# A change to a kernel

A Trainium2 kernel in raw Bass. Each change is traced through the code before it is run; then its result is given, and at the end why.

## The inputs

The reference program's inputs, by name, type and shape:

~~~text
x: float32 [2, 256, 256]
ctx_768: float32 [2, 4096, 192]
mask_BxS_bf1: bool [2, 256]
mask_BxS2_bf1: bool [2, 4096]
L0_xattn_Wq: float32 [256, 256]
L0_xattn_bq: float32 [256]
L0_xattn_Wk: float32 [192, 256]
L0_xattn_bk: float32 [256]
L0_xattn_Wv: float32 [192, 256]
L0_xattn_bv: float32 [256]
L0_xattn_Wo: float32 [256, 256]
L0_xattn_bo: float32 [256]
L0_attn_Uq: float32 [8, 32, 32]
L0_attn_Vq: float32 [8, 32, 32]
L0_attn_bq: float32 [8, 32]
L0_attn_Uk: float32 [8, 32, 32]
L0_attn_Vk: float32 [8, 32, 32]
L0_attn_bk: float32 [8, 32]
L0_attn_Uv: float32 [8, 32, 32]
L0_attn_Vv: float32 [8, 32, 32]
L0_attn_bv: float32 [8, 32]
L0_ffn_gate_w: float32 [16, 256]
L0_ffn_w1: float32 [16, 256, 128]
L0_ffn_w3: float32 [16, 256, 128]
L0_ffn_w2: float32 [16, 128, 256]
L1_xattn_Wq: float32 [256, 128]
L1_xattn_Wk: float32 [192, 128]
L1_xattn_Wv: float32 [192, 256]
L1_xattn_W_film_in: float32 [256, 512]
L1_xattn_b_film_in: float32 [512]
L1_xattn_W_film_out: float32 [256, 512]
L1_xattn_b_film_out: float32 [512]
L1_xattn_g_norm_in: float32 [256]
L1_xattn_b_norm_in: float32 [256]
L1_xattn_g_norm_out: float32 [256]
L1_xattn_b_norm_out: float32 [256]
L1_xattn_g_ffn: float32 [256]
L1_xattn_b_ffn: float32 [256]
L1_xattn_W1: float32 [256, 1024]
L1_xattn_b1: float32 [1024]
L1_xattn_W2: float32 [1024, 256]
L1_xattn_b2: float32 [256]
L1_xattn_log_dt: float32 [256]
L1_xattn_A_re: float32 [256, 64]
L1_xattn_A_im: float32 [256, 64]
L1_xattn_C_re: float32 [256, 64]
L1_xattn_C_im: float32 [256, 64]
L1_xattn_D_skip: float32 [256]
L1_xattn_mod_gate: float32 []
L1_attn_W_Q: float32 [8, 256, 32]
L1_attn_W_K: float32 [8, 256, 32]
L1_attn_W_V: float32 [8, 256, 32]
L1_attn_W_G: float32 [256, 256]
L1_attn_W_O: float32 [256, 256]
L1_attn_gn_weight: float32 [256]
L1_attn_gn_bias: float32 [256]
L1_ffn_W: float32 [32, 256, 256]
L1_ffn_b: float32 [32, 256]
L1_ffn_ids: int32 [8]
L1_ffn_weights: float32 [8]
~~~

## The kernel

This version passes the check below. Parts that the changes do not touch are left out, as marked.

~~~python
import math
import numpy as np
import concourse.bass as bass
from concourse import mybir
F32 = mybir.dt.float32
BF16 = mybir.dt.bfloat16
F32R = mybir.dt.float32r
I32 = mybir.dt.int32
U8 = mybir.dt.uint8
BYTES = {F32: 4, F32R: 4, BF16: 2, I32: 4, U8: 1}
ALU = mybir.AluOpType
ACT = mybir.ActivationFunctionType
AX = mybir.AxisListType
P = 128
# ... lines 15 to 17 left out
NB = 2
S = 256
# ... lines 20 to 34 left out
class Flag:
    def __init__(self, sem, base):
        self.sem, self.base, self.n = sem, base, 0
    def up(self, ins, by=1):
        self.n += by
        return ins.then_inc(self.sem, by)
    def at(self, n):
        return self.sem, self.base + n
# ... lines 43 to 45 left out
    def do(self, ins, flag=None):
        flag = flag or self.own
# ... lines 48 to 52 left out
    def then(self, ins, flag=None):
        self.do(ins, flag)
        self.wait()
def constants():
# ... lines 57 to 61 left out
    scale = base ** (pos / base_len)
# ... lines 63 to 66 left out
    for power in (1, -1):
        for f, s in ((np.cos, 1.0), (np.sin, sign)):
            t = np.repeat(f(angle) * scale ** power, 2, axis=0) * s
# ... lines 70 to 73 left out
def build(nc, ins, out):
# ... lines 75 to 78 left out
    def sb(name, shape, dt=F32):
        size = -(-math.prod(shape[1:]) * BYTES[dt] // 32) * 32
        spot[0] += size
        assert spot[0] <= END, (name, spot[0] - END)
        return nc.alloc_sbuf_tensor_at(name, shape, dt, offset=spot[0] - size)
    def phase_begins(at=None):
        marks.append(spot[0])
        spot[0] = spot[0] if at is None else at
        flags.append([])
    def phase_ends():
        nc.all_engine_barrier()
        spot[0] = marks.pop()
        idle.extend((f.sem, f.base + f.n) for f in flags.pop())
# ... lines 92 to 95 left out
    def flag(name):
        f = Flag(*idle.pop(0)) if idle else Flag(nc.alloc_semaphore(name), 0)
        flags[-1].append(f)
        return f
# ... lines 100 to 133 left out
        ident_made.up(pool.affine_select(out=ident[:, :], in_=ident[:, :], compare_op=ALU.not_equal, fill=1.0,
                                         base=0, pattern=[[-1, P]], channel_multiplier=1))
    run(start_pool, start_vector)
    def norm_stats(src):
        for i in range(NT):
            vec.do(dve.bn_stats(stats[:, i, :], src[:, i, :]))
# ... lines 140 to 144 left out
    def norm_apply(dst, src):
        dve.wait_ge(*ln_root.at(ln_var.n))
        vec.then(dve.reciprocal(rstd[:, :], rstd[:, :]))
        for i in range(NT):
            vec.do(dve.tensor_scalar(dst[:, i, :], src[:, i, :], mv[:, i, 0:1], rstd[:, i:i + 1],
                                     ALU.subtract, ALU.mult), ln_made)
    def norm_vector(dst, src):
        norm_stats(src)
        norm_apply(dst, src)
# ... lines 154 to 156 left out
    def turn_tensor(src, banks=(0, 1)):
        for kt in range(2):
            for i in range(NT):
                t = pe.transpose(bank[:, banks[kt], i * P:(i + 1) * P], src(i, kt), ident[:, :])
# ... lines 161 to 165 left out
    def project_tensor(srcT, w, bias, first_bank):
        for i in range(NT):
            for kt in range(2):
                t = pe.matmul(bank[:, first_bank + i, 0:D], srcT[:, kt, i * P:(i + 1) * P], w[:, kt, :],
                              start=(kt == 0), stop=(kt == 1 and bias is None))
            if bias is not None:
                t = pe.matmul(bank[:, first_bank + i, 0:D], ones[0:1, 0:P], bias, start=False, stop=True)
# ... lines 173 to 183 left out
    below = spot[0]
# ... lines 185 to 188 left out
    spot[0] = below
# ... lines 190 to 200 left out
    def s4_vector():
# ... lines 202 to 205 left out
        vec.then(dve.tensor_scalar(dt_n[:, :], dt_n[:, :], BIG, None, ALU.subtract))
# ... lines 207 to 220 left out
        for dst, src in zip(wch, (are, aim)):
            for t_ in range(2):
                wch_made.up(dve.tensor_scalar(dst[:, t_, :], src[:, t_, :], dt_p[:, t_:t_ + 1], 2.0 ** -HALVINGS,
# ... lines 224 to 230 left out
    def s4_tensor():
        pe.wait_ge(*wch_made.at(4))
        for k, src in enumerate(s4_src):
# ... lines 234 to 236 left out
            t = pe.transpose(bank[:, 7, k % 4 * P:(k % 4 + 1) * P], src[:, :, :].rearrange("p t n -> p (t n)"), ident[:, :])
            if k in (3, 5):
                s4_turned.up(t)
    def s4_scalar():
        for k, dst in enumerate(s4_dst):
# ... lines 242 to 244 left out
            s4T_made.up(act.copy(dst[:, :], bank[:, 7, k % 4 * P:(k % 4 + 1) * P]))
# ... lines 246 to 297 left out
    def load_key_parts(queue, p, a, q):
        cols = slice(q * 1024, (q + 1) * 1024)
# ... lines 300 to 315 left out
    def keys_sync():
# ... lines 317 to 321 left out
        for name, at, n in WEIGHTS:
# ... lines 323 to 339 left out
        for n in range(NBLK):
# ... lines 341 to 343 left out
            cols = slice(blk * BLK, (blk + 1) * BLK)
# ... lines 345 to 375 left out
    def keys_scalar():
# ... lines 377 to 379 left out
        act.preload_act_table(ACT.Identity)
# ... lines 381 to 394 left out
        def key_high(n, m):
# ... lines 396 to 398 left out
            if m < 2:
                kh_done.up(act.activation(kparts[n % 2][:, m, 0, :], bank[:, 2 + m, :], ACT.Identity, bias=bkc[:, m:m + 1]))
# ... lines 401 to 407 left out
        for n in range(NBLK):
# ... lines 409 to 422 left out
            if n == 8:
                act.preload_act_table(ACT.Exp)
# ... lines 425 to 444 left out
    def keys_vector():
        s4 = s4_vector()
        def split_weights():
            dve.wait_ge(*w_high.at(1))
            w_low.up(dve.tensor_tensor(w1l[:, :], wraw1[:, :], w1h[:, :], ALU.subtract))
            dve.wait_ge(*w_high.at(2))
            w_low.up(dve.tensor_tensor(w2l[0:DCM, :], wraw2[0:DCM, :], w2h[0:DCM, :], ALU.subtract))
        def split_turned(n):
            j = n % 2
            dve.wait_ge(*c_high.at(2 * n + 1))
            c_low.up(dve.tensor_tensor(cl[j][:, :], bank[:, 0, :], ch[j][:, :], ALU.subtract))
            dve.wait_ge(*c_high.at(2 * n + 2))
            c_low.up(dve.tensor_tensor(c2[j][DCM:P, :], bank[0:DCM, 1, :], c2[j][0:DCM, :], ALU.subtract))
        def query(mt):
# ... lines 459 to 465 left out
            q_split.up(dve.tensor_tensor(qparts[:, mt, 1, :], qf[:, :], qparts[:, mt, 0, :], ALU.subtract))
        def key_low(n, m):
            dve.wait_ge(*kh_done.at(3 * n + m + 1))
            if m < 2:
                kl_done.up(dve.scalar_tensor_tensor(kparts[n % 2][:, m, 1, :], bank[:, 2 + m, :], bkc[:, m:m + 1],
                                                    kparts[n % 2][:, m, 0, :], ALU.add, ALU.subtract))
            else:
                kl_done.up(dve.tensor_tensor(kparts[n % 2][:, m, 1, :], bank[:, 2 + m, :], kparts[n % 2][:, m, 0, :],
                                             ALU.subtract))
# ... lines 475 to 512 left out
    def keys_tensor():
# ... lines 514 to 554 left out
        def first_max(n, where):
# ... lines 556 to 567 left out
            for a in range(2):
                rows = slice(HALF_P * a, HALF_P * a + NROW)
# ... lines 570 to 645 left out
    st_made, p_made, pv_made, oT_copied, den_made, o_done = (flag(n) for n in (
        "st_made", "p_made", "pv_made", "oT_copied", "den_made", "o_done"))
# ... lines 648 to 667 left out
    def powers_pool():
        pool.wait_ge(*rabs_made.at(1))
        def ts(dst, src, a, b):
            gps.then(pool.tensor_scalar(dst, src, a, b, ALU.mult, ALU.add))
        def tt(dst, a, b, op):
            gps.then(pool.tensor_tensor(dst, a, b, op))
        def cmul(outr, outi, ar, ai, br, bi, u, v):
            tt(u, ar, br, ALU.mult)
            tt(v, ai, bi, ALU.mult)
            tt(outr, u, v, ALU.subtract)
# ... lines 678 to 702 left out
        def keep(dst, src):
            gps.then(pool.tensor_tensor(dst, src.rearrange("p (q g) -> p q g", q=4),
# ... lines 705 to 718 left out
        def extend(pw, m, cur):
            zb = [q[:, :].rearrange("p (q a g) -> p q a g", q=4, a=1).to_broadcast([P, 4, min(m, LA // 4), 32]) for q in zz[cur]]
            for lo in range(0, m, LA // 4):
                n = min(m, LA // 4)
                cmul(pw[0][:, :, m + lo:m + lo + n, :], pw[1][:, :, m + lo:m + lo + n, :],
                     pw[0][:, :, lo:lo + n, :], pw[1][:, :, lo:lo + n, :],
# ... lines 725 to 741 left out
        at = place[p, "rows"]
# ... lines 743 to 753 left out
    def add_rows(p):
        at = place[p, "rows"]
        rows = slice(0, HALF_P + MAX_ROW + 1)
# ... lines 757 to 761 left out
    def heads_sync():
# ... lines 763 to 783 left out
        swaps = [(n, c, lo) for n, w in enumerate((LA, LB)) for lo in range(0, 4 * w * 32, SWAP_COLS) for c in range(2)]
        def swap_out(at):
            for n, c, lo in swaps[2 * at:2 * at + 2]:
                halves_out.up(sp.dma_start(swap_d[n][c][:, lo:lo + SWAP_COLS], half_of((Ap, Bp)[n], c)[:, lo:lo + SWAP_COLS]), 16)
        def swap_in(at):
            for n, c, lo in swaps[2 * at:2 * at + 2]:
                halves_in.up(sp.dma_start(half_of((Ap, Bp)[n], c)[:, lo:lo + SWAP_COLS], swap_d[n][1 - c][:, lo:lo + SWAP_COLS]), 16)
# ... lines 791 to 803 left out
    def heads_tensor():
        def max_step(p, u):
# ... lines 806 to 814 left out
            for a in range(2):
                rows = slice(HALF_P * a, HALF_P * a + NROW)
# ... lines 817 to 840 left out
        def scores(p, j):
# ... lines 842 to 848 left out
            for c in range(2):
                k0 = (2 * j + c) * P
                for a in range(2):
                    rows = slice(HALF_P * a, HALF_P * a + NROW)
# ... lines 853 to 923 left out
    def heads_scalar():
        def exps(p, u):
# ... lines 926 to 929 left out
            p_made.up(act.activation(pT[:, at % 8, :], bank[:, 4 + (at + 1) % 3, :], ACT.Exp))
# ... lines 931 to 1008 left out
    HA, DA = 8, 32
# ... lines 1010 to 1051 left out
    def expert_low(e):
        j = e % WB
        pool.wait_ge(*wh_split.at(2 * e + 1))
        wl_split.up(pool.tensor_tensor(w13p[j][:, 1, :, :, :], w13[j][:, :, :, :], w13p[j][:, 0, :, :, :], ALU.subtract))
        pool.wait_ge(*wh_split.at(2 * e + 2))
        wl_split.up(pool.tensor_tensor(w2p[j][:, 1, :], w2e[j][:, :], w2p[j][:, 0, :], ALU.subtract))
    FILM_ROWS = (slice(0, P), slice(P, DC))
# ... lines 1059 to 1086 left out
        flag(n) for n in ("mA_zero", "pick_made", "sA_scored", "mA_made", "mA_turned", "mT_made", "sT_made", "pA_made",
                          "oA_made", "oA_divided", "oA_turned", "xA_added"))
# ... lines 1089 to 1120 left out
    def low_tensor():
# ... lines 1122 to 1127 left out
        for k, c in enumerate("qkv"):
            pe.wait_ge(*U_turned.at(k + 1))
            for m in range(2):
                for h in range(4):
                    r = slice(h * DA, (h + 1) * DA)
# ... lines 1133 to 1136 left out
        for m in range(2):
            pe.wait_ge(*xT_made.at(5 + m))
            for k in range(2):
                for h in range(4):
                    r = slice(h * DA, (h + 1) * DA)
# ... lines 1142 to 1144 left out
        for i in range(NT):
            for m in range(2):
                for h in range(4):
                    r, at = slice(h * DA, (h + 1) * DA), (2 * i + m) * DA
# ... lines 1149 to 1151 left out
        def scores(i):
# ... lines 1153 to 1160 left out
            for m in range(2):
                for h in range(4):
                    r = slice(h * DA, (h + 1) * DA)
# ... lines 1164 to 1171 left out
        def key_scores(u):
# ... lines 1173 to 1178 left out
            q = slice(b * S, (b + 1) * S)
            for kc in range(2):
                for h in (h0, h0 + 1):
                    r = slice(h * DA, (h + 1) * DA)
                    pe.matmul(bank[:, 4 + h, kc * S:(kc + 1) * S], qk["k"][r, m, b * S + kc * P:b * S + (kc + 1) * P],
                              qk["q"][r, m, q], start=True, stop=False)
                for h in (h0, h0 + 1):
                    r = slice(h * DA, (h + 1) * DA)
                    t = pe.matmul(bank[:, 4 + h, kc * S:(kc + 1) * S], pick[r, m, :], mT[r, q], start=False, stop=True)
            sT_made.up(t)
        def weigh(b, m):
# ... lines 1190 to 1195 left out
            for kc in range(2):
                for to, row in ((m, 0), (2 + m, 1)):
                    for h in range(4):
                        r = slice(h * DA, (h + 1) * DA)
# ... lines 1200 to 1238 left out
    def low_scalar():
# ... lines 1240 to 1246 left out
        for k in range(2):
            act.wait_ge(*low_up.at(2 + k + 1))
            if k == 0:
                act.wait_ge(*lowb_in.at(48))
                act.wait_ge(*lowq_scaled.at(1))
                qk_made[1].up(act.activation(qk["q"][:, 1, :], bank[:, 6, :], ACT.Identity, bias=lowb[:, 0, 1:2],
                                          scale=float(DA) ** -0.5))
            else:
                qk_made[1].up(act.activation(qk["k"][:, 1, :], bank[:, 7, :], ACT.Identity, bias=lowb[:, 1, 1:2]))
# ... lines 1256 to 1264 left out
        def exps(u):
# ... lines 1266 to 1269 left out
            pA_made.up(act.activation(pA[u % 4][:, :, :, :].rearrange("p h k q -> p (h k q)"),
                                      bank[:, at:at + 2, :].rearrange("p h n -> p (h n)"), ACT.Exp))
# ... lines 1272 to 1365 left out
        def up(e):
            b0 = 2 * (e % 3)
            pe.wait_ge(*wh_split.at(2 * e + 1))
            pe.wait_ge(*wl_split.at(2 * e + 1))
            if e >= 3:
                pe.wait_ge(*hid_done.at(e - 2))
            for k in range(2):
                for n, (wp, xp) in enumerate(PRODUCTS):
                    for kt in range(2):
                        t = pe.matmul(bank[:, b0 + k, :], w13p[e % WB][:, wp, k, kt, :], xTp[:, xp, kt, :],
                                      start=(n == 0 and kt == 0), stop=(n == 2 and kt == 1))
            gu_made.up(t)
# ... lines 1378 to 1403 left out
    def moe_scalar():
# ... lines 1405 to 1415 left out
        for i in range(NT):
            prob_made.up(act.activation(prob[:, i, 0:NE], lg[:, i, :], ACT.Exp, bias=nm[:, i:i + 1], accum_out=den[:, i:i + 1]))
# ... lines 1418 to 1435 left out
    def moe_vector():
        norm_vector(xn, x)
        for kt in range(2):
            dve.wait_ge(*xh_split.at(kt + 1))
            xl_split.up(dve.tensor_tensor(xTp[:, 1, kt, :], bank[:, kt, :], xTp[:, 0, kt, :], ALU.subtract))
# ... lines 1441 to 1456 left out
        for i in range(NT):
            vec.do(dve.match_replace(rest[:, i, :], best[:, i, :], prob[:, i, :], 0.0))
        vec.then(dve.tensor_reduce(den[:, :], best[:, :, 0:TOP], AX.X, ALU.add))
        vec.do(dve.reciprocal(den[:, :], den[:, :]))
        vec.then(dve.tensor_tensor(weight[:, :, :], prob[:, :, 0:NE], rest[:, :, 0:NE], ALU.subtract))
# ... lines 1462 to 1469 left out
        def low(e):
            dve.wait_ge(*hh_split.at(e + 1))
            hl_split.up(dve.tensor_tensor(hidp[e % 3][:, 1, :], hid[e % 2][:, :], hidp[e % 3][:, 0, :], ALU.subtract))
# ... lines 1473 to 1493 left out
    H1, D1, KTOP = 4, 32, 32
# ... lines 1495 to 1536 left out
    def load_keys1(b, h, k):
        cols = slice(k * 1024, (k + 1) * 1024)
        r = slice(b * P + h * D1, b * P + (h + 1) * D1)
        for s, part in enumerate((0, 1, 0)):
            k1_in[h][k].up(sp.dma_start(K1s[h][s * D1:(s + 1) * D1, cols].bitcast(F32), k1_parts_d[r, part, cols]), 16)
        k1_in[h][k].up(sp.dma_start(K1s[h][MASK_ROW:NROW1, cols].bitcast(F32), mask_d[b:b + 1, cols]), 16)
    kst = xn[:, 0:2, :].rearrange("p i d -> p (i d)").rearrange("p (t b g) -> p t b g", t=2, b=LB)
    K_made, K_copied, K_stored = flag("K_made"), flag("K_copied"), flag("K_stored")
    def copy_kernel(n, i0, i1, k_bank):
        act.wait_ge(*K_made.at(n + 1))
        K_copied.up(act.copy(kst[:, i0 // 32, :, i0 % 32:i0 % 32 + i1 - i0].rearrange("p b g -> p g b"),
                             bank[:, k_bank, i0 * LB:i1 * LB].rearrange("p (g b) -> p g b", b=LB)))
    def prep_sync():
        wq1_in.up(sp.dma_start(wq1[:, :, :], halves("L1_xattn_Wq")), 16)
        for k in range(4):
            load_keys1(0, 0, k)
        for k, n in enumerate(("g_norm_in", "b_norm_in")):
            norm_in_in.up(sp.dma_start(norm_in[:, k, :], row("L1_xattn_" + n).to_broadcast([P, D])), 16)
        for h in range(1, H1):
            for k in range(4):
                load_keys1(0, h, k)
        sp.wait_ge(*xh_made1.at(2))
        for k, a in enumerate((xt_, xh_)):
            x_kept.up(sp.dma_start(xkeep_d[k], a[:, :, :]), 16)
    def prep_pool():
        qone_made.up(pool.memset(qs1[MASK_ROW:NROW1, :, :].bitcast(F32), 1.0))
        pool.wait_ge(*wq1_in.at(16))
        pool.wait_ge(*qone_made.at(1))
        wq3_made.up(pool.tensor_scalar(wq3[:, :, :, :], wq1[:, :, :].rearrange("p k (h a d) -> p (k h) a d", h=H1, a=1)
                                       .to_broadcast([P, 2 * H1, 3, D1]), 1.0, 0.0, ALU.mult, ALU.add))
        pool.wait_ge(*norm_in_in.at(32))
        pool.wait_ge(*wq3_made.at(1))
        pool.wait_ge(*ln_made.at(4 * 5))
        xh_made1.up(pool.tensor_tensor(xh_[:, :, :], xh_[:, :, :], norm_in[:, 0:1, :].to_broadcast([P, NT, D]), ALU.mult))
        pool.wait_ge(*xh_made1.at(1))
        xh_made1.up(pool.tensor_tensor(xh_[:, :, :], xh_[:, :, :], norm_in[:, 1:2, :].to_broadcast([P, NT, D]), ALU.add))
    def prep_tensor():
        for n in range(IN_LOW, 8):
            m = kernel_piece(n, K_BANK)
        K_made.up(m)
        pe.wait_ge(*ln_made.at(4 * 4))
        turn_tensor(tokens_of(xt_))
        for n in range(8, IN_PREP):
            m = kernel_piece(n, K_BANK - 1)
        K_made.up(m)
        pe.wait_ge(*wq3_made.at(1))
        pe.wait_ge(*xT_made.at(10))
    def query_product(h):
        for kt in range(2):
            t = pe.matmul(bank[0:MASK_ROW, 4 + h, :], wq3[:, kt * H1 + h, :, :].rearrange("p a d -> p (a d)"), xT[:, kt, :],
                          start=(kt == 0), stop=(kt == 1))
        q1_made.up(t)
    def query_high(h):
        act.wait_ge(*q1_made.at(h + 1))
        q1_high.up(act.activation(qs1[0:MASK_ROW, h:NB * H1:H1, :], bank[0:MASK_ROW, 4 + h, :].rearrange("p (b s) -> p b s", b=NB),
                                  ACT.Identity, scale=1.0 / math.sqrt(D1)))
    def query_low(h):
        low = slice(2 * D1, MASK_ROW)
        dve.wait_ge(*q1_high.at(h + 1))
        q1_low.up(dve.scalar_tensor_tensor(qs1[low, h:NB * H1:H1, :], bank[low, 4 + h, :].rearrange("p (b s) -> p b s", b=NB),
                                           1.0 / math.sqrt(D1), qs1[low, h:NB * H1:H1, :], ALU.mult, ALU.subtract))
    def prep_scalar():
        norm_scalar(3)
        copy_kernel(0, 4 * IN_LOW, 32, K_BANK)
        turn_scalar(4)
        copy_kernel(1, 32, 4 * IN_PREP, K_BANK - 1)
        norm_scalar(4)
    def prep_vector():
        norm_vector(xt_, x)
        vec.wait()
        norm_vector(xh_, xt_)
    run(prep_sync, prep_pool, prep_vector, prep_scalar, prep_tensor)
    NG, NGQ = 40, 10
    edge = [g // NGQ * 1024 + g % NGQ * 1024 // NGQ for g in range(NG)] + [S2]
    NQ = 8
    NEX = 12
# ... lines 1613 to 1627 stand in the diff
    tmask = sb("tmask", [P, NT])
    assert spot[0] <= LATER, spot[0] - LATER
    spot[0] = LATER
    cn = [sb(f"cn{j}", [P, 4, DC]) for j in range(NCN)]
    total += [sb(f"total{i}", [P, S2]) for i in (1, 2)]
    aT = [xT[:, j, :].rearrange("p (c q) -> p c q", c=4) for j in range(2)]
    c0 = xn[:, :, 0:DC]
    ctxn_d = ins["ctx_768"].rearrange("b (c p) d -> b p c d", p=P)
# ... lines 1636 to 1648 stand in the diff
        return 3 * (t // H1) + t % H1
    LAST = NTL - 1
    LATE = NTL - 2
    def pieces_of(s, k):
        return ([("cut", s - 2, k)] * (2 <= s <= NTL) + [("new", s + 1, k)] * (s + 1 < NTL)
                + [("cut", LAST, k - 1)] * (s == NTL and k > 0))
    order = [("new", 0, k) for k in range(4)]
    for s in range(NTL + 1):
        for k in range(4):
            order += pieces_of(s, k)
    order += [("cut", LAST, 3)]
    nth = {what: at for at, what in enumerate(order)}
    quads = {}
    for grp in range(NGRP - 1):
        first = 4 * grp + 6
        spots = [(first + j // 2, j % 2 * 2) for j in range(NQ)]
        if grp == NGRP - 2:
            spots = [(first, 0), (first, 2)] + [(first + 1, k) for k in range(4)] + [(first + 2, k) for k in range(2)]
        for n, (s, k) in enumerate(spots):
            quads[4 * s + k] = (grp, n)
    MINUS_TURN, MARK_AT = 5, 3
    K_FIRST, K_LAST = 3, 3 + 15 - IN_PREP
    def best_sync():
        tm_in.up(sp.dma_start(tm8[:, :], ins["mask_BxS_bf1"].rearrange("b (t p) -> p (b t)", p=P)), 16)
        for t, g0 in enumerate((4 * IN_LOW, 0)):
            sp.wait_ge(*K_copied.at(2 * t + 1))
            for q in range(4):
                at = t * P + q * 32
                K_stored.up(sp.dma_start(K_rows[:, :, at + g0:at + 32], kst[32 * q:32 * q + LA, t, :, g0:32]), 16)
        def load_context(at):
            if at >= NCN:
                sp.wait_ge(*c0_made.at(at - NCN + 1))
            cn_in[at % NCN].up(sp.dma_start(cn[at % NCN][:, :, :],
                                            ctxn_d[at // (2 * NQ)][:, at % NQ * 4:at % NQ * 4 + 4, :]), 16)
        for at in range(NCN):
            load_context(at)
        def after_cut(t):
            sp.wait_ge(*s_made.at(nth["cut", t, 3] + 1))
        at = NCN
        for s in range(6, NTL + 1):
            if s < 6 + H1:
                for k in range(4):
                    sp.wait_ge(*s_made.at(nth["cut", s - 2, k] + 1))
                    load_keys1(1, s - 6, k)
            if s == NTL - 1:
                after_cut(LAST - 3)
                for k in range(4):
                    tabs_in.up(sp.dma_start(tabs[:, k, :, :], ins["dft"][k].rearrange("(t p) n -> p t n", p=P)), 16)
            if s == NTL:
                after_cut(LAST - 2)
                film_in.up(sp.dma_start(wvf1[:, :, :], wvf_d[0:P]), 16)
                film_in.up(sp.dma_start(wvf2[:, :, :], wvf_d[P:DC]), 16)
                for k, n in enumerate(("in", "out")):
                    film_in.up(sp.dma_start(gb[:, k, :], row("L1_xattn_b_film_" + n).to_broadcast([P, 2 * D])), 16)
                for k, n in enumerate(NAMES):
                    vecs_in.up(sp.dma_start(vecs[:, k, :], row("L1_xattn_" + n).to_broadcast([P, D])), 16)
            for k in range(4):
                if 4 * s + k in quads:
                    load_context(at)
                    at += 1
        after_cut(LAST - 1)
        sp.wait_ge(*x_kept.at(32))
        film_in.up(sp.dma_start(xh[:, :, :], xkeep_d[1]), 16)
        ff_in.up(sp.dma_start(W1[:, :, :], halves("L1_xattn_W1")), 16)
        after_cut(LAST)
        film_in.up(sp.dma_start(mgate[:, :], ins["L1_xattn_mod_gate"].rearrange("(a n) -> a n", a=1).to_broadcast([P, 1])), 16)
        sp.wait_ge(*K_stored.at(16 * 8))
        KT_in.up(sp.dma_start(KT[:, :, :], K_d.rearrange("(t p) d -> p t d", p=P)), 16)
        while at < NQ * NGRP:
            load_context(at)
            at += 1
        vecs_in.up(sp.dma_start(xt[:, :, :], xkeep_d[0]), 16)
# ... lines 1721 to 1724 left out
    def best_tensor():
        def piece(what, t, k):
            b, qt, h = t // 8, t // H1 % 2, t % H1
            at = nth[what, t, k]
            q = slice(qt * P, (qt + 1) * P)
# ... lines 1730 to 1734 left out
            else:
                if k < 3:
                    pe.wait_ge(*below_made.at(3 * t + k + 1))
                else:
                    pe.wait_ge(*last_below.at(t + 1))
            if at >= 3:
                pe.wait_ge(*s_taken.at(at - 2))
            for c in range(2):
                keys = slice((2 * k + c) * 512, (2 * k + c + 1) * 512)
                m = pe.matmul(bank[:, b0 + c, :], qs1[0:NROW1, b * H1 + h, q], K1s[h][0:NROW1, keys],
                              start=True, stop=(what == "new"))
                if what == "cut":
                    m = pe.matmul(bank[:, b0 + c, :], minus[:, :], below[:, keys], start=False, stop=True)
            s_made.up(m)
        def sum_over(t):
            pe.wait_ge(*over_made.at(t + 1))
            if t:
                pe.wait_ge(*over_in.at(t))
            pe.wait_ge(*aT_made.at(total_turned.n))
            over_summed.up(pe.matmul(bank[0:1, 6, 0:1], count[:, :], ones[:, 0:1], start=True, stop=True))
        def turn_quad(grp, n):
# ... lines 1756 to 1762 left out
            pe.wait_ge(*over_in.at(over_summed.n))
            for c in range(4):
                k0 = (4 * n + c) * P
                m = pe.transpose(bank[:, 6, c * P:(c + 1) * P], total[grp % 3][:, k0:k0 + P], ident[:, :])
            total_turned.up(m)
        def weigh_quad(grp, n):
            at = NQ * grp + n
            pe.wait_ge(*aT_made.at(at + 1))
            pe.wait_ge(*cn_in[at % NCN].at(16 * (at // NCN + 1)))
            if n == 0 and grp:
                pe.wait_ge(*c0_copied.at(grp))
            for c in range(4):
                m = pe.matmul(bank[:, 7, grp % 2 * 256:grp % 2 * 256 + DC], aT[at % 2][:, c, :], cn[at % NCN][:, c, :],
                              start=(n == 0 and c == 0), stop=(n == NQ - 1 and c == 3))
            c0_made.up(m)
        pe.wait_ge(*qone_made.at(1))
        query_product(0)
        query_product(1)
        piece("new", 0, 0)
        piece("new", 0, 1)
        pe.wait_ge(*K_copied.at(2))
        query_product(2)
        pe.wait_ge(*q1_low.at(2))
        piece("new", 0, 2)
        piece("new", 0, 3)
        query_product(3)
        for g in range(4 * (NTL + 1)):
            s, k = g // 4, g % 4
            if g == 2 * 4:
                pe.wait_ge(*minus_made.at(1))
            if g == K_LAST + 1:
                pe.wait_ge(*K_copied.at(3))
            sums_now = s > 0 and k == (s < NTL)
            for what in pieces_of(s, k):
                if sums_now and what[0] == "new":
                    if s == 1:
                        pe.wait_ge(*q1_low.at(H1))
                    sum_over(s - 1)
                    sums_now = False
                piece(*what)
            if sums_now:
                sum_over(s - 1)
            if K_FIRST <= g <= K_LAST:
                if g == K_FIRST:
                    pe.wait_ge(*q1_low.at(H1))
                m = kernel_piece(IN_PREP + g - K_FIRST, K_BANK)
                if g == K_LAST:
                    K_made.up(m)
            if g - 1 in quads:
                weigh_quad(*quads[g - 1])
            if g in quads and g - 1 in quads:
                turn_quad(*quads[g])
            if g + 1 in quads and g not in quads:
                turn_quad(*quads[g + 1])
        piece("cut", LAST, 3)
        for n in range(NQ):
            turn_quad(NGRP - 1, n)
            if n:
                weigh_quad(NGRP - 1, n - 1)
        weigh_quad(NGRP - 1, NQ - 1)
        for i in range(NT):
            pe.wait_ge(*c0_copied.at(i + 1))
            for k, (lo, n) in enumerate(((0, P), (P, DCM))):
                m = pe.transpose(bank[0:n, 4 + k, i * P:(i + 1) * P], c0[:, i, lo:lo + n], ident[:, :])
                if i == NT - 1:
                    c0_turned.up(m)
    def best_scalar():
        def copy_scores(t, k):
            at = nth["new", t, k]
            b0 = 2 * (at % 3)
            act.wait_ge(*s_made.at(at + 1))
            if t % H1 == 0 and t >= 3 * H1:
                act.wait_ge(*total_turned.at(NQ * (t // H1 - 2)))
            if t == 3:
                act.wait_ge(*x_kept.at(32))
# ... lines 1838 to 1846 stand in the diff
            lsum_made.up(act.activation(lsum[:, j:j + 1], ssum[:, j:j + 1], ACT.Ln, scale=float(H1)))
        def exp_bias(t):
            j = t % 2
# ... lines 1850 to 1856 stand in the diff
            below_made.up(act.activation(below[:, part], home(t)[:, part], ACT.Relu, bias=steep_thr[:, t % 2:t % 2 + 1],
                                         scale=steep[:, t % 2:t % 2 + 1]), n)
        def exps(t, k):
            at = nth["cut", t, k]
            b0 = 2 * (at % 3)
            if k == 0:
                act.wait_ge(*ebias_made.at(t + 1))
            act.wait_ge(*s_made.at(at + 1))
            s_taken.up(act.activation(home(t)[:, k * 1024:(k + 1) * 1024], bank[:, b0:b0 + 2, :].rearrange("p c n -> p (c n)"),
                                      ACT.Exp, bias=ebias[:, t % 2:t % 2 + 1]))
        def copy_quad(grp, n):
            at = NQ * grp + n
            act.wait_ge(*total_turned.at(at + 1))
            if at >= 2:
                act.wait_ge(*c0_made.at(at - 1))
            aT_made.up(act.copy(xT[:, at % 2, :], bank[:, 6, :]))
        act.preload_act_table_set("natural_log_exp_and_others")
        query_high(0)
        query_high(1)
        copy_scores(0, 0)
        copy_scores(0, 1)
        query_high(2)
        copy_scores(0, 2)
        copy_scores(0, 3)
        query_high(3)
        for s in range(NTL + 1):
            for k in range(4):
                if 4 * s + k in quads:
                    copy_quad(*quads[4 * s + k])
                for what, t, piece in pieces_of(s, k):
                    if what == "new":
                        copy_scores(t, piece)
                    else:
                        exps(t, piece)
                if 4 * s + k == MINUS_TURN:
                    minus_made.up(act.activation(minus[:, :], identb[:, :], ACT.Identity, scale=-DEEP))
# ... lines 1893 to 1898 stand in the diff
                        sum_best(s - 1)
                    if k == 2:
                        log_sum(s - 1)
# ... lines 1902 to 1907 stand in the diff
                        sum_best(s - 1)
                        log_sum(s - 1)
                        exp_bias(s - 1)
        exps(LAST, 3)
        for n in range(NQ):
            copy_quad(NGRP - 1, n)
        for k, n in enumerate((P, DCM)):
            act.wait_ge(*c0_turned.at(k + 1))
            c0T_made.up(act.copy(c0T[k][:, :], bank[0:n, 4 + k, :]))
    def best_vector():
        def candidates(t, k):
            dve.wait_ge(*s_taken.at(nth["new", t, k] + 1))
            if t and k == 0:
                dve.wait_ge(*over_made.at(t))
# ... lines 1922 to 1944 stand in the diff
            over_in.up(dve.tensor_copy(over_i[t % 2][:, :], bank[0:1, 6, 0:1]))
# ... lines 1946 to 1965 stand in the diff
            if t == LATE:
                dve.wait_ge(*added.at(4 * nth_added(t - 1) - 3 + k))
            else:
                dve.wait_ge(*late_added.at(k + 1))
            late_added.up(dve.tensor_tensor(total[(NGRP - 1) % 3][:, part], total[(NGRP - 1) % 3][:, part], home(t)[:, part], ALU.add))
        def copy_c0(grp):
            dve.wait_ge(*c0_made.at(NQ * (grp + 1)))
            if grp == 0:
                dve.wait_ge(*tmask_made.at(1))
                dve.wait_ge(*K_stored.at(16 * 8))
            c0_copied.up(dve.tensor_scalar(c0[:, grp, :], bank[:, 7, grp % 2 * 256:grp % 2 * 256 + DC], tmask[:, grp:grp + 1],
                                           None, ALU.mult))
        query_low(0)
        query_low(1)
        for s in range(NTL + 1):
            for k in range(4):
                if s == 1 and k == 0:
                    over_to_sbuf(0)
                    settle(0)
                if s < NTL:
                    candidates(s, k)
                if s == 0 and k % 2:
                    query_low(2 + k // 2)
                if k == (s < NTL) and 2 <= s <= NTL:
                    over_to_sbuf(s - 1)
                    settle(s - 1)
            if s < NTL:
                rounds(s)
            if s == 1:
                dve.wait_ge(*tm_in.at(16))
                tmask_made.up(dve.tensor_copy(tmask[:, :], tm8[:, :]))
            if s >= 9 and (s - 9) % H1 == 0:
                copy_c0((s - 9) // H1)
        for t in (LATE, LAST):
            for k in range(4):
                add_late(t, k)
                if (t, k) == (LAST, 0):
                    copy_c0(NGRP - 2)
# ... lines 2004 to 2024 stand in the diff
                    mark_last(t + 1)
                continue
            acc = total[t // H1 % 3]
            for k in range(4):
                if k == MARK_AT:
                    mark_last(t + 1)
                part = slice(k * 1024, (k + 1) * 1024)
                pool.wait_ge(*s_taken.at(nth["cut", t, k] + 1))
                if added.n >= 4:
                    pool.wait_ge(*added.at(added.n - 3))
                added.up(pool.tensor_tensor(acc[:, part], acc[:, part], home(t)[:, part], ALU.add))
    run(best_sync, best_pool, best_vector, best_scalar, best_tensor)
    phase_ends()
    HR, DR = 8, 32
    KA = 8
    phase_begins(END - 53 * 1024)
    wr_ = {c: sb(f"wr_{c}", [P, 2, D]) for c in "QKVGO"}
    rtab = sb("rtab", [P, 4, 2, S])
    rmask = sb("rmask", [P, 3, P])
    gnv = sb("gnv", [P, 2, D])
    ids = sb("ids", [1, KA], I32)
    wts = sb("wts", [P, KA])
    wsel = sb("wsel", [P, KA, 2, D])
    bsel = sb("bsel", [P, KA, D])
    wmix = sb("wmix", [P, 2, D])
    bmix = sb("bmix", [P, D])
    ret_in, rmask_one, rmask_made = (flag(n) for n in ("ret_in", "rmask_one", "rmask_made"))
    ids_in, wsel_in, mixed = flag("ids_in"), flag("wsel_in"), flag("mixed")
    NRET = 6 + 2 + 4 + 2
    def ret_load_sync():
        ids_in.up(sp.dma_start(ids[:, :], row("L1_ffn_ids")), 16)
        ids_in.up(sp.dma_start(wts[:, :], row("L1_ffn_weights").to_broadcast([P, KA])), 16)
        for c in "QKV":
            for k in range(2):
                ret_in.up(sp.dma_start(wr_[c][:, k, :].rearrange("p (h e) -> p h e", h=HR),
                                       ins["L1_attn_W_" + c][:, k * P:(k + 1) * P, :].rearrange("h p e -> p h e")), 16)
        sp.wait_ge(*ids_in.at(32))
        for k in range(KA):
            a = sp.value_load(ids[0:1, k:k + 1], min_val=0, max_val=31)
            wsel_in.up(sp.dma_start(wsel[:, k, :, :], ins["L1_ffn_W"][bass.ds(a, 1), :, :]
                                    .rearrange("a (t p) d -> p (a t) d", p=P)), 16)
            wsel_in.up(sp.dma_start(bsel[:, k, :], ins["L1_ffn_b"][bass.ds(a, 1), :].to_broadcast([P, D])), 16)
        for c in "GO":
            ret_in.up(sp.dma_start(wr_[c][:, :, :], halves("L1_attn_W_" + c)), 16)
        for k in range(4):
            ret_in.up(sp.dma_start(rtab[:, k, :, :], ins["rotary"][k].rearrange("(t p) n -> p t n", p=P)), 16)
        for k, n in enumerate(("weight", "bias")):
            ret_in.up(sp.dma_start(gnv[:, k, :], row("L1_attn_gn_" + n).to_broadcast([P, D])), 16)
    def ret_load_pool():
        rmask_one.up(pool.memset(rmask[:, :, :], 1.0))
        pool.wait_ge(*rmask_one.at(1))
        for k in (0, 2):
            rmask_made.up(pool.affine_select(out=rmask[:, k, :], in_=rmask[:, k, :], compare_op=ALU.is_ge, fill=0.0, base=0,
                                             pattern=[[1, P]], channel_multiplier=-1))
            pool.wait_ge(*rmask_made.at(rmask_made.n))
        pool.wait_ge(*ret_in.at(16 * NRET))
    def mix_vector():
        wm = wmix[:, :, :].rearrange("p t d -> p (t d)")
        dve.wait_ge(*wsel_in.at(16 * 2 * KA))
        vec.do(dve.tensor_scalar(wm, wsel[:, 0, :, :].rearrange("p t d -> p (t d)"), wts[:, 0:1], None, ALU.mult))
        vec.then(dve.tensor_scalar(bmix[:, :], bsel[:, 0, :], wts[:, 0:1], None, ALU.mult))
        for k in range(1, KA):
            vec.do(dve.scalar_tensor_tensor(wm, wsel[:, k, :, :].rearrange("p t d -> p (t d)"), wts[:, k:k + 1], wm,
                                            ALU.mult, ALU.add))
            vec.then(dve.scalar_tensor_tensor(bmix[:, :], bsel[:, k, :], wts[:, k:k + 1], bmix[:, :], ALU.mult, ALU.add),
                     mixed if k == KA - 1 else None)
    phase_begins(ahead_top)
    Kf = sb("Kf", [P, 2, 2, D])
    Kf_made, Kf_copied = flag("Kf_made"), flag("Kf_copied")
    mod = sb("mod", [P, 2, NT, 2 * D])
    Yf = sb("Yf", [P, 2, 2, NB, D])
# ... lines 2096 to 2154 left out
        def up(m):
            if m >= 2:
                pe.wait_ge(*ffh_made.at(m - 1))
            for kt in range(2):
                t = pe.matmul(bank[:, 2 + m % 2, :], W1g[:, kt, m * P:(m + 1) * P], xT[:, kt, :], start=(kt == 0), stop=(kt == 1))
            ff_up.up(t)
# ... lines 2161 to 2169 left out
    def film_scalar():
# ... lines 2171 to 2177 left out
        for m in range(MT):
            act.wait_ge(*ff_up.at(m + 1))
            ffh_made.up(act.activation(ffh[:, m, :], bank[:, 2 + m % 2, :], ACT.Gelu, bias=b1g[:, m:m + 1]))
        norm_scalar(6)
    def film_vector():
# ... lines 2183 to 2203 left out
        for ft in range(2):
# ... lines 2205 to 2215 left out
            vec.do(dve.tensor_tensor(Yf[:, 0, ft, :, :], Yf[:, 0, ft, :, :], tmpf[:, 0, :, :], ALU.subtract), Yf_made)
# ... lines 2217 to 2278 left out
    def ret_pool():
# ... lines 2280 to 2282 left out
        for b in range(NB):
            pool.wait_ge(*g_done.at(b + 1))
            for k, dst in enumerate((gnw, gnb)):
                gn_made.up(pool.tensor_tensor(dst[:, 2 * b:2 * b + 2, :], gr[:, 2 * b:2 * b + 2, :],
                                              gnv[:, k:k + 1, :].to_broadcast([P, 2, D]), ALU.mult))
                pool.wait_ge(*gn_made.at(2 * b + k + 1))
    def ret_tensor():
# ... lines 2290 to 2301 left out
        def project_pair(c, b, done):
# ... lines 2303 to 2306 left out
            done.up(t)
        for b in range(NB):
            project_pair("V", b, v_made)
        def scores(n):
# ... lines 2311 to 2313 left out
            for lo, w, at in ((0, 2 * P, 0), (P, P, 2 * P)):
                for h in range(4):
                    r = slice(h * DR, (h + 1) * DR)
                    t = pe.matmul(bank[:, h, at:at + w], qkr["K"][r, m, b * S + lo:b * S + lo + P],
                                  qkr["Q"][r, m, b * S + lo:b * S + lo + w], start=True, stop=True)
            r_scored.up(t)
        def weigh(n):
# ... lines 2321 to 2324 left out
            for lo, kt, c in ((0, 0, slice(0, 2)), (P, 1, slice(2, 3))):
                for h in range(4):
                    cols = slice((4 * m + h) * DR, (4 * m + h + 1) * DR)
                    t = pe.matmul(bank[h * DR:(h + 1) * DR, 4 + n % 2, lo:S], vr[:, b * 2 + kt, cols],
# ... lines 2329 to 2337 left out
        def turn_batch(src, b, to_bank, done):
            for kt in range(2):
                for t_ in range(2):
                    t = pe.transpose(bank[:, to_bank, (2 * kt + t_) * P:(2 * kt + t_ + 1) * P], src(2 * b + t_, kt), ident[:, :])
            done.up(t)
        def project_batch(w, b, done):
            for i in (2 * b, 2 * b + 1):
                for kt in range(2):
                    t = pe.matmul(bank[:, 4 + i, 0:D], xT[:, kt, i * P:(i + 1) * P], w[:, kt, :], start=(kt == 0), stop=(kt == 1))
                done.up(t)
# ... lines 2348 to 2375 left out
    def ret_scalar():
# ... lines 2377 to 2399 left out
        def copy_batch(b, from_bank, turned_, done):
            act.wait_ge(*turned_.at(b + 1))
            done.up(act.copy(xT[:, :, b * S:(b + 1) * S], bank[:, from_bank, :].rearrange("p (k n) -> p k n", k=2)))
# ... lines 2403 to 2419 left out
    def ret_vector():
# ... lines 2421 to 2425 left out
        for k, (c, m) in enumerate(ROTATED):
            dve.wait_ge(*rot_made.at(k + 1))
            ctab, stab = (rtab[:, 2 * (c == "K") + half, m:m + 1, :].to_broadcast([P, NB, S]) for half in range(2))
            turned_q, raw, part = (a.rearrange("p (b s) -> p b s", b=NB) for a in (qkr[c][:, m, :], bank[:, 2 + k, :], rtmp[:, :]))
            vec.do(dve.tensor_tensor(part, raw, stab, ALU.mult))
# ... lines 2431 to 2457 left out
        for b in range(NB):
# ... lines 2459 to 2472 left out
            for i in tiles:
                vec.do(dve.tensor_scalar(xn[:, i, :], x[:, i, :], mv[:, i, 0:1], rstd[:, i:i + 1], ALU.subtract, ALU.mult), n_made)
# ... lines 2475 to 2503 left out
~~~

## The check

Each version is built for the chip and then run in the instruction-level simulator with its race detector on. The run must end, and the outputs must be finite and agree with the reference within bounds. A version can fail by a data race, a semaphore race, a deadlock, NaN or inf, wrong values, a read of memory that it has not written, or a refusal by the build. The simulator fills memory that was never written with NaN and refuses most reads of bytes that still belong to an earlier tile. The race detector takes semaphore waits and drains, with what follows from them, as order. Queue order serves between TensorE's matmuls and transposes, except in the row-tile case below; on another engine it does not order a compute instruction's write after an earlier compute instruction's read, whatever the distance. It also counts as data races, when nothing orders them, two engines on one PSUM bank and 32-partition quadrant, reads included; two matmuls from different row tiles of one tiling mode into one bank and quadrant; and two Pool instructions in which different Q7 cores both read or both write the same 16 partitions, the cores being counted from each operand's start partition. A wait on an engine's compute instruction covers its earlier compute instructions. Most reads of SBUF or PSUM bytes last written under another tensor's name are refused, padding included.

## Change 1, to the kernel above

~~~diff
--- before.py
+++ after.py
@@ -1613,15 +1613,15 @@
     NCN = 4
     LOW, LOW_EDGE, FAR = -3e38, -2e38, 2.0 ** 60
     STEEP, DEEP = 2.0 ** 36, 2.0 ** 60
-    NCAND = 7
+    LOOKED = (3, 4, 5, 7)
     below = sb("below", [P, S2], BF16)
     minus = sb("minus", [P, P], BF16)
-    cand = sb("cand", [P, NG, 8])
-    cleft = sb("cleft", [P, NG * 8])
-    top = [sb(f"top{j}", [P, KTOP]) for j in range(2)]
+    tops = sb("tops", [P, KTOP + NG * 8 + KTOP])
+    cand = tops[:, KTOP:KTOP + NG * 8].rearrange("p (g k) -> p g k", k=8)
+    unused = sb("unused", [P, KTOP - 8 + NG * 8])
     count, steep = sb("count", [P, 1]), sb("steep", [P, 2])
     over_i = [sb(f"over_i{j}", [1, 1], I32) for j in range(2)]
-    ntop, steep_thr, rim = sb("ntop", [P, 2]), sb("steep_thr", [P, 2]), sb("rim", [P, 2, 2])
+    ntop, steep_thr = sb("ntop", [P, 2]), sb("steep_thr", [P, 2])
     etop = sb("etop", [P, KTOP])
     ssum, lsum, ebias = (sb(n, [P, 2]) for n in ("ssum", "lsum", "ebias"))
     tm8 = sb("tm8", [P, NT], U8)
@@ -1636,13 +1636,23 @@
     flagged = dve.alloc_register("flagged")
     minus_made = flag("minus_made")
     cn_in = [flag(f"cn_in{j}") for j in range(NCN)]
-    s_made, s_taken, sel, over_made, over_summed, over_in, exact, picked = (flag(n) for n in (
-        "s_made", "s_taken", "sel", "over_made", "over_summed", "over_in", "exact", "picked"))
+    s_made, s_taken, sel, over_made, over_summed, over_in, exact, ntop_made = (flag(n) for n in (
+        "s_made", "s_taken", "sel", "over_made", "over_summed", "over_in", "exact", "ntop_made"))
     lsum_made, ebias_made, added, below_made, steep_usual, e_summed = (flag(n) for n in (
         "lsum_made", "ebias_made", "added", "below_made", "steep_usual", "e_summed"))
     late_added, last_below = flag("late_added"), flag("last_below")
     total_turned, aT_made, c0_made, c0_copied, tm_in, tmask_made, c0_turned, c0T_made = (flag(n) for n in (
         "total_turned", "aT_made", "c0_made", "c0_copied", "tm_in", "tmask_made", "c0_turned", "c0T_made"))
+    def top_of(t, r=None):
+        at = t % 2 * (KTOP + NG * 8)
+        if r is None:
+            return tops[:, at:at + KTOP]
+        at += 8 * (r if t % 2 else (r + 1) % 4)
+        return tops[:, at:at + 8]
+    def first_of(t):
+        return top_of(t, 0)[:, 0:1]
+    def last_of(t):
+        return top_of(t, 3)[:, 7:8]
     def home(t):
         return total[t // H1 % 3] if t % H1 == 0 else work[(3 * (t // H1) + t % H1 - 1) % 3]
     def nth_added(t):
@@ -1838,9 +1848,15 @@
             if t % H1 and nth_added(t) > 3:
                 act.wait_ge(*added.at(4 * (nth_added(t) - 4) + k + 1))
             s_taken.up(act.copy(home(t)[:, k * 1024:(k + 1) * 1024], bank[:, b0:b0 + 2, :].rearrange("p c n -> p (c n)")))
+        def negate_top(t):
+            act.wait_ge(*exact.at(NEX * (t + 1)))
+            if t >= 2:
+                act.wait_ge(*ebias_made.at(t - 1))
+            ntop_made.up(act.activation(ntop[:, t % 2:t % 2 + 1], first_of(t), ACT.Identity, scale=-1.0))
         def sum_best(t):
             j = t % 2
-            e_summed.up(act.activation(etop[:, :], top[j][:, :], ACT.Exp, bias=ntop[:, j:j + 1], accum_out=ssum[:, j:j + 1]))
+            act.wait_ge(*ntop_made.at(t + 1))
+            e_summed.up(act.activation(etop[:, :], top_of(t), ACT.Exp, bias=ntop[:, j:j + 1], accum_out=ssum[:, j:j + 1]))
         def log_sum(t):
             j = t % 2
             act.wait_ge(*e_summed.at(t + 1))
@@ -1850,7 +1866,7 @@
             act.wait_ge(*lsum_made.at(t + 1))
             ebias_made.up(act.activation(ebias[:, j:j + 1], lsum[:, j:j + 1], ACT.Identity, bias=ntop[:, j:j + 1], scale=-1.0))
         def mark_below(t, k, n):
-            act.wait_ge(*picked.at(t + 1))
+            act.wait_ge(*exact.at(NEX * (t + 1)))
             if t:
                 act.wait_ge(*s_made.at(nth["cut", t - 1, k + n - 1] + 1))
             part = slice(k * 1024, (k + n) * 1024)
@@ -1893,6 +1909,8 @@
                 if 4 * s + k == K_LAST:
                     copy_kernel(2, 4 * IN_PREP, 64, K_BANK)
                 if 1 <= s < NTL:
+                    if k == 1:
+                        negate_top(s - 1)
                     if k % 2:
                         mark_below(s - 1, k - 1, 2 if k == 1 else 1)
                     if k == 1:
@@ -1902,6 +1920,8 @@
                     if k == 3:
                         exp_bias(s - 1)
                 if s == NTL:
+                    if k == 0:
+                        negate_top(s - 1)
                     if k < 3:
                         mark_below(s - 1, k, 1)
                     if k == 0:
@@ -1922,23 +1942,21 @@
             for g in range(NGQ * k, NGQ * (k + 1)):
                 m = dve.max(cand[:, g, :], home(t)[:, edge[g]:edge[g + 1]])
             sel.up(m)
-        def take8(dst, src, left, done):
+        def take8(dst, src, done):
             dve.wait_ge(*done.at(done.n))
             done.up(dve.max(dst, src))
             dve.wait_ge(*done.at(done.n))
-            done.up(dve.match_replace(left, dst, src, LOW))
+            done.up(dve.match_replace(src, dst, src, LOW))
         def rounds(t):
-            j = t % 2
             if t >= 2:
                 dve.wait_ge(*ebias_made.at(t - 1))
-            left = cleft[:, 0:NG * NCAND].rearrange("p (g k) -> p g k", k=NCAND)
-            take8(top[j][:, 0:8], cand[:, :, 0:NCAND], left, sel)
-            for k in range(1, KTOP // 8 - 1):
-                take8(top[j][:, 8 * k:8 * k + 8], left, left, sel)
+            for r in range(3):
+                take8(top_of(t, r), cand[:, :, 0:LOOKED[r]], sel)
             dve.wait_ge(*sel.at(sel.n))
-            sel.up(dve.max(top[j][:, KTOP - 8:KTOP], left))
+            sel.up(dve.max(top_of(t, 3), cand[:, :, 0:LOOKED[3]]))
             dve.wait_ge(*sel.at(sel.n))
-            over_made.up(dve.tensor_scalar(cleft[:, :], cand[:, :, :].rearrange("p g k -> p (g k)"), top[j][:, KTOP - 1:KTOP], None,
+            lo = KTOP if t % 2 else 8
+            over_made.up(dve.tensor_scalar(unused[:, :], tops[:, lo:lo + KTOP - 8 + NG * 8], last_of(t), None,
                                            ALU.is_ge, ALU.add, accum_out=count[:, :]))
         def over_to_sbuf(t):
             dve.wait_ge(*over_summed.at(t + 1))
@@ -1946,20 +1964,21 @@
         def settle(t):
             j = t % 2
             dve.wait_ge(*over_in.at(t + 1))
-            dve.wait_ge(*steep_usual.at(2 * max(t + 1, 2)))
+            dve.wait_ge(*steep_usual.at(max(t + 1, 2)))
             dve.reg_load(flagged, over_i[j][0:1, 0:1])
+            part = slice(3 * 1024, 4 * 1024)
             with dve.If_ne(flagged, P * KTOP):
-                for k in range(KTOP // 8):
-                    take8(top[j][:, 8 * k:8 * k + 8], home(t)[:, :], home(t)[:, :], exact)
-                exact.up(dve.memset(rim[:, 0, j:j + 1], LOW_EDGE))
-                exact.up(dve.memset(rim[:, 1, j:j + 1], 0.0))
+                for r in range(4):
+                    take8(top_of(t, r), home(t)[:, :], exact)
+                dve.wait_ge(*exact.at(exact.n))
+                exact.up(dve.tensor_scalar(home(t)[:, part], home(t)[:, part], LOW_EDGE, 0.5, ALU.is_lt, ALU.subtract))
+                dve.wait_ge(*exact.at(exact.n))
+                exact.up(dve.tensor_scalar(home(t)[:, part], home(t)[:, part], -LOW_EDGE, None, ALU.mult))
                 exact.up(dve.memset(steep[:, j:j + 1], 1.0))
                 exact.up(dve.memset(steep_thr[:, j:j + 1], FAR))
             with dve.If_eq(flagged, P * KTOP):
-                dve.tensor_scalar(steep_thr[:, j:j + 1], top[j][:, KTOP - 1:KTOP], STEEP, None, ALU.mult).then_inc(exact.sem, 1)
-                dve.tensor_scalar(rim[:, 0, j:j + 1], top[j][:, KTOP - 1:KTOP], 1.0, None, ALU.mult).then_inc(exact.sem, NEX - 1)
+                dve.tensor_scalar(steep_thr[:, j:j + 1], last_of(t), STEEP, None, ALU.mult).then_inc(exact.sem, NEX)
             dve.wait_ge(*exact.at(NEX * (t + 1)))
-            picked.up(dve.tensor_scalar(ntop[:, j:j + 1], top[j][:, 0:1], -1.0, None, ALU.mult))
         def add_late(t, k):
             part = slice(k * 1024, (k + 1) * 1024)
             dve.wait_ge(*s_taken.at(nth["cut", t, k] + 1))
@@ -2004,21 +2023,18 @@
         copy_c0(NGRP - 1)
     def best_pool():
         for j in range(2):
-            steep_usual.up(pool.memset(rim[:, 1, j:j + 1], 1.0))
             steep_usual.up(pool.memset(steep[:, j:j + 1], -STEEP))
         def mark_last(t):
-            j, part = t % 2, slice(3 * 1024, 4 * 1024)
-            pool.wait_ge(*picked.at(t + 1))
+            part = slice(3 * 1024, 4 * 1024)
+            pool.wait_ge(*exact.at(NEX * (t + 1)))
             if t:
                 pool.wait_ge(*s_made.at(nth["cut", t - 1, 3] + 1))
-            last_below.up(pool.tensor_scalar(below[:, part], home(t)[:, part], rim[:, 0, j:j + 1], rim[:, 1, j:j + 1],
-                                             ALU.is_lt, ALU.is_equal))
+            last_below.up(pool.tensor_scalar(below[:, part], home(t)[:, part], last_of(t), None, ALU.is_lt))
         mark_last(0)
         for t in range(NTL):
             pool.wait_ge(*below_made.at(3 * (t + 1)))
             if t < LATE:
                 pool.wait_ge(*last_below.at(t + 1))
-                steep_usual.up(pool.memset(rim[:, 1, t % 2:t % 2 + 1], 1.0))
                 steep_usual.up(pool.memset(steep[:, t % 2:t % 2 + 1], -STEEP))
             if t % H1 == 0 or t >= LATE:
                 if t < LAST:
~~~

### Trace

1. The diff, hunk by hunk.
 - Buffers: `cand`, `cleft`, `top[0]`, `top[1]` give way to one `tops` [128, 384], with `cand` as columns 32:352 of it. `unused` is [128, 344]. `rim` goes.
 - Flags and helpers: `picked` becomes `ntop_made`. `top_of`, `first_of` and `last_of` are added.
 - ACT: `negate_top` writes `ntop`. `sum_best` waits on `ntop_made`. `mark_below` waits on `exact`.
 - ACT loop: `negate_top(s - 1)` is called at k == 1 (s < NTL) or k == 0 (s == NTL).
 - DVE: `take8` works in place. `rounds` looks at 3, 4, 5, 7 columns of each group, and the count covers 344 columns.
 - DVE `settle`: half the `steep_usual` count, a new exact branch, no write of `rim` and no `picked`.
 - Pool: one memset per reset. `mark_last` waits on `exact` and reads `last_of(t)`.

2. Layout. KTOP = 32 and NG = 40, so `tops` has 32 + 320 + 32 = 384 columns. For even t, `at` = 0 and r = 0, 1, 2, 3 sit at columns 8, 16, 24, 0. For odd t, `at` = 352 and they sit at 352, 360, 368, 376. The count reads 8:352 for even t (r = 0..2, then `cand`) and 32:376 for odd t (`cand`, then r = 0..2). Both are 344 columns, the width of `unused`. `last_of(t)` is column 7 or 383. Every index lies in bounds.

3. Space. Removed: 1280 + 1280 + 2·128 bytes, plus `rim` padded to 32, which is 2848. Added: 1536 + 1376 = 2912. Growth is 64 bytes per partition; the total against `LATER` cannot be formed from the printed lines.

4. Does the selection still count right? The 24 picked values are overwritten in `cand` by LOW, so each is counted once, in its top columns. If a group hides a value too deep, the count normally departs from P·KTOP and the exact branch runs. Columns 0:3, then 0:4, 0:5, 0:7 are all written by `candidates` under the name `tops`. Each `take8` waits on `sel` before and between its two instructions. Nothing wrong here for ordinary data.

5. Do the `exact` increments total NEX = 12 on both branches? The exact branch has four `take8` calls at 2 each = 8, two `tensor_scalar`, two `memset`: 12. The other branch has one increment of NEX. The waits at NEX·(t+1) are met only when the whole branch has completed, and DVE itself waits there. Counts agree: 12, 24, and 192 for t = 15.

6. Does the exact branch leave a proper `home`? A taken value (LOW = -3e38) gives (1 - 0.5)·2e38 = 1e38, and the others give -1e38. `is_lt` against `last_of` then gives 0 for the taken and 1 for the rest. Finite and of the right sense.

7. `steep_usual`. The two opening memsets give 2, then one per t < 14. `settle(t)` waits for max(t+1, 2): at t = 2 that is 3, the reset of t = 0; at t = 15 it is 16, and 2 + 14 = 16. No deadlock, and `steep` is protected: that reset follows `below_made` and `last_below`.

8. `ntop`. `negate_top(t)` waits for `exact`, and from t = 2 for `ebias_made.at(t - 1)`, which follows `exp_bias(t - 2)` and so ACT's earlier reads of the slot. `sum_best` waits on `ntop_made.at(t + 1)`, and `exp_bias` follows through `e_summed` and `lsum_made`. In the ACT stream the new wait stands just before the call of `mark_below` that needs the same `exact` value, so no new cycle appears.

9. Who reads the top columns, and may `rounds(t)` overwrite them? The readers of t - 2 on other engines are now ACT (`sum_best`, `negate_top`) and Pool (`mark_last`). `rounds(t)` has one guard: `dve.wait_ge(*ebias_made.at(t - 1))`. For ACT this suffices, since `exp_bias(t - 2)` comes after its other reads. Does anything cover Pool's read?

10. Run t = 2. Pool's `mark_last(0)` waits `exact` at 12 and reads `last_of(0)`, column 7. DVE's `rounds(2)` runs `sel.up(dve.max(top_of(t, 3), ...))`, writing columns 0:8. A chain must run from the end of `mark_last(0)` to that write. Its only increment is `last_below` = 1.

11. Who waits on `last_below` at 1? PE in `piece("cut", 0, 3)`, and Pool itself. `pieces_of(2, 3)` places cut(0, 3) at s = 2, k = 3. The DVE waits before the write are these:
 - `candidates(2, k)`: `s_taken` of new(2, k), copied by ACT at s = 1, when no cut has run.
 - `over_to_sbuf(1)`: `over_summed` at 2, from `sum_over(1)`. PE issues it at s = 2, k = 1, before new(3, 1), hence after cut(0, 0) and cut(0, 1), which wait only on ACT's `below_made`. cut(0, 3) is later.
 - `settle(1)`: `steep_usual.at(2)`, which is only the two opening memsets, issued before `mark_last(0)`.
 - `ebias_made.at(1)`: ACT's `exp_bias(0)`, whose inputs are `lsum_made`, `ntop_made` and `exact`, none from Pool.

12. Could ACT carry an order from Pool? `copy_scores` waits on `added` only when `nth_added(t) > 3`; nth_added(3) = 3, so not by then. `x_kept` descends from the Pool work of an earlier stage. `aT_made` in `sum_over(1)` stands at 0, as no quad is turned before g = 23. None of these follows `mark_last(0)`.

13. A middle trip, t = 6. The reader is `mark_last(4)`, issued in Pool's iteration 3 after the reset for t = 3. `settle(5)` waits `steep_usual.at(6)`, which is exactly that reset, one instruction too early. `copy_scores(6, 3)` waits `added` at 4·(5 - 4) + 4 = 8, the second added tile, t = 2; before its last add stands `mark_last(3)`. Again `mark_last(4)` is not covered. The last trip t = 15 would need `mark_last(13)`, in iteration 12. `settle(14)` waits 15, the reset of t = 12, which precedes it. The gap repeats.

14. Did the removed code need this order? Pool then read `rim`, written by DVE in `settle(t)`. There the wait on `steep_usual` for the reset of t - 2 followed `last_below.at(t - 1)`, so the order was in place. The new read moved to a buffer that DVE writes earlier, in `rounds(t)`, ahead of `settle(t)`'s wait. The Trainium skill's architecture page says the engines run in parallel and synchronize only through semaphores, so the time usually between the two is no order.

15. Hidden lines: 1730 to 1734 open `piece`, and the printed `else` is where `last_below` is taken; the printed lines hold no chain. The operand itself is legal: a [P, 1] fp32 scalar in SBUF for Pool, no PSUM.

16. Weighing. Counts, layout and the ACT side hold. The fault expected on every schedule, first met at `rounds(2)`, is the unordered pair: Pool's read of `tops` column 7 in `mark_last(0)` against DVE's write of columns 0:8. The values would probably come out right, but the race detector should report a data race.

Verdict before the run: it fails with a data race (chance of passing: 6 in 100).

### Result

The version failed with a data race.

~~~text
RaceCondition: Single-core race (core 0)
WRITE(tops_10661) without proper synchronization with prior op READ(tops_10661) which is Pool instruction #304, but this WRITE is only synchronized with Pool instructions through #303.
Prior Instruction I-10862 :  PL TensorScalarPtr wait:S[o_done]>=28 out=[dt.bfloat16@below_10659_set+3072:[[4096, 128], [1, 1024]]] in=[dt.float32@total0_10414_set+3072:[[4096, 128], [1, 1024]], dt.float32@tops_10661_set+7:[[384, 128], [1, 1]]] op0=AluOpType.is_lt reverse0=False op1=AluOpType.bypass reverse1=False apply_transpose=False is_tensor_scalar_addr=False is_scalar_tensor_tensor=False is_tensor_tensor_scan=False negate_second_output=False  update:S[key_in11]++1
Current Instruction I-11332 : DVE Max wait:S[p_made]>=608 out=[dt.float32@tops_10661_set:[[384, 128], [1, 8]]] in=[dt.float32@tops_10661_set+32:[[384, 128], [8, 40], [1, 7]]]  update:S[p_made]++1
~~~

## Trying a fix

Steps 9 to 14 found this fault: Pool #304, reading `tops` column 7, is `mark_last(0)`; the DVE Max writing columns 0:8 is in `rounds(2)`. The repair must order `mark_last(t - 2)` before `rounds(t)`: waiting for `last_below` at t - 1 covers both parities.

~~~diff
--- before.py
+++ after.py
@@ -1951,4 +1951,5 @@
             if t >= 2:
                 dve.wait_ge(*ebias_made.at(t - 1))
+                dve.wait_ge(*last_below.at(t - 1))
             for r in range(3):
                 take8(top_of(t, r), cand[:, :, 0:LOOKED[r]], sel)
~~~

`mark_last(t - 2)` raises `last_below` to t - 1, so its read ends before any top column of that parity is rewritten. The new risk is a cycle: that Pool work needs cut(t - 3, 3) and `settle(t - 2)`, neither of which needs `rounds(t)`. Later increments follow Pool's own waits on `last_below`. No space is added. A second fault hidden behind the first, perhaps in left-out lines, is the main doubt. Chance of passing: 88 in 100.

The patched version passed the check.

The run confirms that the added wait supplies the missing order, without a cycle, in the simulator; the patched version was not run on a chip. It cures the fault and keeps the whole change. The wait stands earlier than it must: `mark_last` reads from the block of r = 3 alone, so the wait could stand later, just before `sel.up(dve.max(top_of(t, 3), ...))`.

## Why change 1 failed

The rule is in the Trainium skill's architecture page: engines run in parallel, and only semaphores order one against another. A write must therefore be ordered after every earlier read of its bytes on another engine, not just after those on the engine that the old guard covers.

Before the change Pool read `rim`, and `settle(t)` wrote it behind the `steep_usual` wait. A chip is exposed too: an overwritten threshold would give a wrong mask, however much time usually lies between (not run).

The trace in hindsight. One detail of step 13 is false: the reset of t = 3 is not "one instruction too early". With `MARK_AT` = 3, the three adds for k = 0, 1, 2 stand between it and `mark_last(4)`; that reset still does not cover the read. Step 13 also passes over the quad that PE turns at g = 23 (ACT copies it at g = 24), before the `sum_over(5)` that `rounds(6)` follows through `over_to_sbuf(5)`. Some of its waits, in lines 1756 to 1762, are left out, so the gap at t = 6 is inferred. Step 11's "wait only on ACT's `below_made`" leaves out the `s_taken` wait printed in `piece`, which ACT also raises, so its conclusion holds. Its list of DVE waits also omits `tm_in.at(16)`, raised by the first DMA of `best_sync`, which does not follow `mark_last(0)` either. Steps 9 to 11 decided it.

Recounted and right: 344 columns, 64 bytes of growth, a rise of `exact` by 12 on each branch, 2 + 14 = 16 increments of `steep_usual`, and at t = 6 the reset of t = 3 standing before `mark_last(4)`.

The message settles t = 2. The later trips of step 13 were not seen to fail, since the first race ended the run; in the patched version the wait covers them as well. Step 16's "The values would probably come out right" was not tested. The trace named no second fault, and the patched version showed none.

To carry over. When a change makes another engine read a value from the buffer where it is computed instead of from a copy, find the next write of that buffer and check that a wait before that write covers the new reader; a wait that protected the old copy may come too late.
